# A change to a kernel

A Trainium2 kernel in raw Bass. Each change is traced through the code before it is run; then its result is given, and at the end why.

## The inputs

From the reference program:

~~~python
kernel_name = 'mk_prb_d2_jaxref_r8_26be14'
~~~

The reference program's inputs, by name, type and shape:

~~~text
L0_attn_x: float32 [32, 256, 128]
L0_attn_Wq: float32 [128, 128]
L0_attn_bq: float32 [128]
L0_attn_Wk: float32 [128, 128]
L0_attn_bk: float32 [128]
L0_attn_Wv: float32 [128, 128]
L0_attn_bv: float32 [128]
L0_attn_Wo: float32 [128, 128]
L0_attn_bo: float32 [128]
L0_ffn_gate_w: float32 [8, 128]
L0_ffn_wg: float32 [8, 128, 176]
L0_ffn_wu: float32 [8, 128, 176]
L0_ffn_wd: float32 [8, 176, 128]
L0_ffn_swg: float32 [128, 352]
L0_ffn_swu: float32 [128, 352]
L0_ffn_swd: float32 [352, 128]
L1_attn_Wq: float32 [128, 128]
L1_attn_bq: float32 [128]
L1_attn_Wk: float32 [128, 128]
L1_attn_bk: float32 [128]
L1_attn_Wv: float32 [128, 128]
L1_attn_bv: float32 [128]
L1_attn_Wu: float32 [128, 128]
L1_attn_bu: float32 [128]
L1_attn_Wo: float32 [128, 128]
L1_attn_bo: float32 [128]
L1_attn_scale: float32 [128]
L1_ffn_w_router: float32 [8, 128]
L1_ffn_w1: float32 [8, 128, 512]
L1_ffn_b1: float32 [8, 512]
L1_ffn_w2: float32 [8, 512, 128]
L1_ffn_b2: float32 [8, 128]
~~~

## The kernel

This version passes the check below. Parts that the changes do not touch are left out, as marked.

~~~python
import itertools
from contextlib import ExitStack
import concourse.bass as bass
import numpy as np
from concourse import mybir
from concourse.alu_op_type import AluOpType as ALU
F32 = mybir.dt.float32
I32 = mybir.dt.int32
BF16 = mybir.dt.bfloat16
F32R = mybir.dt.float32r
ACT = mybir.ActivationFunctionType
AX = mybir.AxisListType.X
P = 128
B, S, C = 32, 256, 128
TOK = B * S
NT = TOK // P
GT = 4
NG = NT // GT
ST = 16
NS = NT // ST
GPS = ST // GT
E = 8
K = 2
SLOTS = 256
HALF = SLOTS // P
SUB = 2 * HALF
NHALVES = (K * TOK - E) // SLOTS + E
NTILES = (NHALVES + 1) // 2
# ... lines 29 to 36 left out
H1, D1 = 8, 16
HEADS32 = 32 // D1
ROWTILES = P // 32
F0 = 176
F0P = 192
F0T = F0 - P
# ... lines 43 to 47 left out
NARROW = 32
# ... lines 49 to 56 left out
STATS = ({0: (0, 1, 2, 3), 1: (4, 5), 2: (6, 7), 3: (8, 9), 4: (10,), 5: (11,), 6: (12,), 7: (13, 14), 8: (15,)},
         {n - 5: (n,) for n in range(8, 16)})
COLUMNS = ({s + 1: g for s, g in STATS[0].items()},
           {1: (0, 1, 2, 3), 2: (4, 5), 3: (6, 7), **{n - 4: (n,) for n in range(8, 16)}})
LOGITS = ({s + (2 if s else 1): g for s, g in STATS[0].items()},
          {1: (0, 1, 2, 3), 3: (4, 5), 4: (6, 7), **{n - 3: (n,) for n in range(8, 16)}})
# ... lines 63 to 76 left out
LEAD = 2
STEPS0 = NG + LEAD + 2
STEPS1 = NG + LEAD + 3
NSTAGE, NIN, NOUT, NJOIN, NSIDE = 4, 4, 4, 3, 6
# ... lines 81 to 89 left out
LAST_ADD = {2 * g + 11: g for g in range(13)}
# ... lines 91 to 96 stand in the diff
    return sum(len(g) for s, g in LOGITS[layer].items() if s < step)
# ... lines 98 to 104 stand in the diff
    p = np.arange(P)
    blocks = {
        "ident": np.eye(P),
        "before": p[:, None] < p[None, :],
        "causal": 0.5 * (p[:, None] <= p[None, :]),
# ... lines 110 to 115 stand in the diff
        "number": p[:, None],
        "twice": 2 * (np.arange(NT)[None, :] * P + p[:, None]),
    }
    at, cols = {}, 0
# ... lines 120 to 122 left out
    return np.concatenate([b.astype(np.float32) for b in blocks.values()], axis=1), at
# ... lines 124 to 128 left out
        self.e, self.sem, self.n = engine, sem, 0
# ... lines 130 to 133 left out
def build(nc, t, out):
    const_np, at = constants()
    with ExitStack() as ctx:
        pe, dve, act, pool, sp = nc.tensor, nc.vector, nc.scalar, nc.gpsimd, nc.sync
        def sb(name, shape, dt=F32):
            return ctx.enter_context(nc.sbuf_tensor(name, shape, dt))
        def sem(name):
            return ctx.enter_context(nc.semaphore(name))
# ... lines 142 to 147 left out
        place_of_xT = sb("place_of_xT", [P, NT * P + 16])
# ... lines 149 to 162 stand in the diff
        rstd = sb("rstd", [P, NT])
# ... lines 164 to 168 left out
        logit = [sb(f"logit{i}", [P, ST, E]) for i in range(2)]
# ... lines 170 to 176 left out
        before = [sb(f"before{i}", [P, NG, 8 + E]) for i in range(2)]
# ... lines 178 to 183 left out
        starts_i = [sb(f"starts_i{n}", [P, E], I32) for n in range(2)]
# ... lines 185 to 191 stand in the diff
        ident = const("ident")
        wo1s = w_attn1[:, 4 * C:5 * C]
# ... lines 194 to 207 left out
        a0 = plan_of("a0")
# ... lines 209 to 213 left out
        v0 = [a0(f"v{i}", [P, 512]) for i in range(2)]
        kvT0 = [a0(f"kvT{i}", [P, 2 * P]) for i in range(2)]
        mix0 = [a0(f"mix{i}", [P, 2 * C]) for i in range(2)]
# ... lines 217 to 223 stand in the diff
        w0_hi = a0("w_hi", [P, SPLIT0], F32R)
        w0 = a0("w", [P, W_LAYER0])
        w0_lo = nc.alloc_sbuf_tensor_at("a0_w_lo", [P, SPLIT0], F32R, offset=a0.at[0] - 4 * W_LAYER0)
        a1 = plan_of("a1")
        rows1 = [a1(f"rows{i}", [P, ST, ROW]) for i in range(1, NS)]
        k1 = a1("k", [P, 512])
        a1("gap", [P, NSTAGE * 2 * W0COLS + NIN * SUB * ROW - (NS - 1) * ST * ROW - 512])
        q1 = [a1(f"q{i}", [P, 512]) for i in range(2)]
        e1 = [a1(f"e{i}", [P, 512]) for i in range(2)]
        sq1 = a1("sq", [P, 512])
        uo1 = [a1(f"uo{i}", [P, 512]) for i in range(2)]
        u1 = [a1(f"u{1 - i}", [P, 512]) for i in range(2)][::-1]
        kh1 = [[a1(f"kh{i}{s}", [P, 512]) for s in range(HEADS32)] for i in range(2)]
        th1 = [a1(f"th{i}", [P, 512]) for i in range(2)]
        ktok1 = a1("ktok", [P, 2 * P])
        kv1 = [a1(f"kv{i}", [P, 2 * P]) for i in range(2)]
        en1 = [[a1(f"en{half}{i}", [P, 1024]) for i in range(2)] for half in range(2)]
# ... lines 241 to 243 left out
        x_hi = [ex(f"x_hi{i}", [P, 512], F32R) for i in range(2)]
        x_lo = [ex(f"x_lo{i}", [P, 512], F32R) for i in range(2)]
        tile_out = [ex(f"tile_out{i}", [P, SUB, C]) for i in range(NOUT)]
        w_hi = [ex(f"w_hi{i}", [P, 2, 512], F32R) for i in range(2)]
        hid = [[ex(f"hid{i}{c}", [P, 512]) for c in range(NC1)] for i in range(2)]
        gate_s = [ex(f"gate_s{i}", [P, 512]) for i in range(2)]
        b2o = ex("b2o", [P, 2, C])
# ... lines 251 to 255 left out
        stage = (stage0, stage1)
        w_lo = [[nc.alloc_sbuf_tensor_at(f"ex_w_lo{layer}{i}", [P, 2, (W0COLS, W1COLS)[layer]], F32R, offset=a)
                 for i, a in enumerate(places)] for layer, places in enumerate(stage_at)]
        pair = [ctx.enter_context(nc.psum_tensor(f"pair{i}", [P, 1024], F32)) for i in range(4)]
        bank = [pair[i // 2][:, 512 * (i % 2):512 * (i % 2 + 1)] for i in range(8)]
        x_dma = [sem(f"x_dma{g}") for g in range(NG)]
        const_dma, small_dma, out_dma = sem("const_dma"), sem("small_dma"), sem("out_dma")
        weight0_dma, weight1_dma = sem("weight0_dma"), sem("weight1_dma")
        w0_hi_here, w0_lo_here, xT_hi_here, xT_lo_here = sem("w0_hi_here"), sem("w0_lo_here"), sem("xT_hi_here"), sem("xT_lo_here")
        consts1_made = sem("consts1_made")
        dummy_dma, padding_dma, tails_dma = sem("dummy_dma"), sem("padding_dma"), sem("tails_dma")
        dve_own, act_own, pool_own = sem("dve_own"), sem("act_own"), sem("pool_own")
# ... lines 268 to 273 stand in the diff
        table_made, table_done = sem("table_made"), sem("table_done")
        send_dma = [sem(f"send_dma{i}") for i in range(NS)]
        q0_done, kv0_done, q0_exp, k0_exp, v0_ready = sem("q0_done"), sem("kv0_done"), sem("q0_exp"), sem("k0_exp"), sem("v0_ready")
        q0_ready, k0_ready, state0_done, kvT0_ready = sem("q0_ready"), sem("k0_ready"), sem("state0_done"), sem("kvT0_ready")
        mix0_done, mix0_ready, y0_done, x_att = sem("mix0_done"), sem("mix0_ready"), sem("y0_done"), sem("x_att")
        sg_done, su_done, sh_tanh, sh_s_ready, sh_ready = sem("sg_done"), sem("su_done"), sem("sh_tanh"), sem("sh_s_ready"), sem("sh_ready")
        in_dma = [sem(f"in_dma{i}") for i in range(NIN)]
        stage_dma = [sem(f"stage_dma{i}") for i in range(NSTAGE)]
        ret_dma = [sem(f"ret_dma{i}") for i in range(NOUT)]
        w_hi_here, w_lo_here, x_hi_here, x_lo_here = sem("w_hi_here"), sem("w_lo_here"), sem("x_hi_here"), sem("x_lo_here")
        xt_done, up_done, act_done, hid_ready = sem("xt_done"), sem("up_done"), sem("act_done"), sem("hid_ready")
        down_done, side_ready, out_ready = sem("down_done"), sem("side_ready"), sem("out_ready")
        joined_dma = [sem(f"joined_dma{i}") for i in range(NJOIN)]
# ... lines 287 to 293 stand in the diff
        y1_done, x_new, inv_ready = sem("y1_done"), sem("x_new"), sem("inv_ready")
# ... lines 295 to 301 left out
        def xTg(g):
            return xT[:, GT * g:GT * g + GT, :]
        def flat(ap):
            return ap.rearrange("p a b -> p (a b)")
# ... lines 306 to 312 stand in the diff
            for j in range(i - NOUT + 1, i + 1):
# ... lines 314 to 364 left out
        def tensor_program():
# ... lines 366 to 371 left out
            def logits(layer, groups, b, first=0):
                pe.wait_ge(xT_ready, layer * NG + groups[-1] + 1)
# ... lines 374 to 379 stand in the diff
                pe.matmul(bank[b][:, ST * E:2 * ST * E], ones_bf[:], flat(choice_bf[:]), start=True, stop=True).then_inc(ranks_done, 1)
            def tile_table(layer, b):
                pe.wait_ge(table_made, layer + 1)
                pe.matmul(bank[b][:, 0:160], ones[:], flat(spread[:]), start=True, stop=True).then_inc(table_done, 1)
            def bias_by_token(b, a, n):
                pe.matmul(blocks(bank[b], n), ones_r[:, 0:P], bias[:, a:a + n].unsqueeze(1).to_broadcast([P, 512 // n, n]),
                          start=True, stop=False, skip_group_check=True)
            def bias_by_feature(b, a):
                pe.matmul(bank[b], bias[:, a:a + C], ones_r[:], start=True, stop=False)
# ... lines 389 to 393 left out
            def queries0(g):
# ... lines 395 to 401 stand in the diff
                if g + LEAD > TABLE[0]:
# ... lines 403 to 460 left out
            def columns0(step, k):
                groups = COLUMNS[0].get(step, ())
# ... lines 463 to 470 stand in the diff
            pe.wait_ge(const_dma, 16)
            for n in range(GPS):
# ... lines 473 to 480 left out
            for step in range(LEAD, STEPS0):
                g, e = step - LEAD, step - LEAD - 1
# ... lines 483 to 497 stand in the diff
                    tile_table(0, 0)
                if new:
                    shared_gate(g, 1)
                    keys_values0(g, 1)
# ... lines 502 to 507 stand in the diff
                    shared_up(g, 2)
# ... lines 509 to 514 left out
            def rows_to_columns(layer, n, b):
                i = layer * NTILES + n
# ... lines 517 to 527 stand in the diff
                    pe.matmul(o[:, of_half], wh, x_lo[i % 2][:, of_half], start=False, stop=False)
                    m = pe.matmul(o[:, of_half], wl, x_hi[i % 2][:, of_half], start=False, stop=True)
                return m
            def banks_of_up0(n):
                if n == 0:
                    pe.wait_ge(q0_ready, NG)
# ... lines 534 to 546 left out
            def down0(n):
                if n >= 1:
                    pe.wait_ge(out_ready, n)
# ... lines 550 to 556 stand in the diff
                m.then_inc(down_done, 1)
            def up1(n, c):
                i = NTILES + n
                if c == 0:
                    pe.wait_ge(w_lo_here, i + 1)
                    pe.wait_ge(x_lo_here, i + 1)
                if n >= 1:
                    pe.wait_ge(act_done, 2 * NTILES + NC1 * (n - 1) + c + 1)
                product(bank[c], i, c * P).then_inc(up_done, 1)
            def down1(n):
                i = NTILES + n
                b = 5 + n % 2
# ... lines 569 to 575 stand in the diff
                m.then_inc(down_done, 1)
            def next_layer(n):
                if n in EX_COLUMNS or n in (EX_LOGITS, EX_RANKS):
                    pe.wait_ge(x_lo_here, min(n + 2, NTILES))
# ... lines 580 to 601 left out
            def q_of(g):
# ... lines 603 to 629 stand in the diff
            def state1(g):
# ... lines 631 to 641 stand in the diff
                if i == 0:
# ... lines 643 to 665 left out
            def gather(e, s):
# ... lines 667 to 669 left out
                for tile in range(GT):
# ... lines 671 to 684 stand in the diff
                    m = pe.matmul(bank[2][:, i * C:(i + 1) * C], uo1[y % 2][:, i * P:(i + 1) * P], wo1s, start=True, stop=True)
                m.then_inc(y1_done, 1)
            pe.wait_ge(out_ready, NTILES)
            pe.wait_ge(consts1_made, 1)
            for step in range(LEAD, STEPS1):
                g, e, y = step - LEAD, step - LEAD - 1, step - LEAD - 2
                new, old, last = 0 <= g < NG, 0 <= e < NG, 0 <= y < NG
                if new:
                    q_of(g)
# ... lines 694 to 704 stand in the diff
                if step in RANKS[1]:
                    ranks(1, RANKS[1][step], ranks_bank(1, step))
                if step == TABLE[1]:
# ... lines 708 to 713 stand in the diff
                    u_of(g)
                    if last:
# ... lines 716 to 735 stand in the diff
                        pe.wait_ge(kv1_ready, g + 1)
                    pe.wait_ge(tot_here, y + 1)
# ... lines 738 to 750 left out
        def vector_program():
# ... lines 752 to 879 left out
            def biases(a, b):
                own(dve.tensor_copy(bias[:, a:b], bias_raw[:, a:b]))
                own(dve.tensor_tensor(bias_raw[:, a:b], bias_raw[:, a:b], bias[:, a:b].bitcast(F32), ALU.subtract))
                own(dve.tensor_scalar(bias_raw[:, a:b], bias_raw[:, a:b], const("row")[:, 1:2], None, ALU.mult))
                return dve.scalar_tensor_tensor(bias[:, a:b], bias[:, a:b].bitcast(F32), const("row")[:, 0:1], bias_raw[:, a:b], ALU.mult, ALU.add)
            def constants_once():
                dve.wait_ge(const_dma, 16)
                dve.wait_ge(small_dma, NSMALL * 16)
                dve.tensor_copy(before_bf[:], const("before"))
# ... lines 889 to 894 stand in the diff
                dve.wait_ge(w0_hi_here, 1)
                dve.tensor_scalar(w0[:, SD0:], w0[:, SD0:], 0.5, None, ALU.mult)
                dve.tensor_tensor(w0_lo[:], w0[:, 0:SPLIT0], w0_hi[:].bitcast(F32), ALU.subtract).then_inc(w0_lo_here, 1)
# ... lines 898 to 904 stand in the diff
            def queries0(g):
# ... lines 906 to 908 left out
                dve.scalar_tensor_tensor(q0[g % 2][:], bank[0], bq0p1[:], q0e[:], ALU.add, ALU.max).then_inc(q0_ready, 1)
            def keys0(g, h):
                src = blocks(bank[1 + h], 2 * C)
# ... lines 912 to 973 left out
            def split_weights(layer, n):
# ... lines 975 to 985 stand in the diff
                other, gate1, gate2, gate = (gate_t[i % NSIDE][:, k, :, :] for k in range(4))
                mine = tile_first[layer][:, 2 * n:2 * n + 2].unsqueeze(2).to_broadcast([P, 2, HALF])
# ... lines 988 to 994 left out
                dve.tensor_tensor(gate, gate1, gate2, ALU.add)
                dve.scalar_tensor_tensor(address[i % NSIDE][:], other, 0.0, r[:, :, :, TOK2], ALU.not_equal, ALU.add).then_inc(side_ready, 1)
# ... lines 997 to 1008 stand in the diff
                by_half = o[:].rearrange("p (h s) c -> p h s c", h=2)
                b2 = stage[1][i % NSTAGE][:, :, F1 + NC1 * C + NC1:F1 + NC1 * C + NC1 + C]
                gate = gate_t[i % NSIDE][:, 3, :, :].rearrange("p h s -> p (h s)")
# ... lines 1012 to 1020 stand in the diff
# ... lines 1021 to 1028 left out
            for n in range(NTILES + 1):
# ... lines 1030 to 1040 left out
                for g in EX_SHIFT.get(n, ()):
# ... lines 1042 to 1057 stand in the diff
                dve.wait_ge(u1_tanh, g + 1)
                if g == 1:
                    results_back(dve, NTILES - 1)
                dve.scalar_tensor_tensor(u1[g % 2][:], th1[1][:], 1.0, bank[1], ALU.add, ALU.mult).then_inc(u1_ready, 1)
# ... lines 1062 to 1065 left out
            def mask_energies(e, s):
# ... lines 1067 to 1070 left out
                dve.tensor_tensor(blocks(en1[0][i % 2][:]), blocks(pair[2][:]),
                                  const("causal").unsqueeze(1).to_broadcast([P, 8, P]), ALU.mult).then_inc(en_dve, 1)
            def gated(e):
                dve.wait_ge(av_done, 2 * (e + 1))
# ... lines 1075 to 1083 stand in the diff
                own(dve.tensor_scalar(r[:, 2, :], r[:, 1, :], float(C) ** -0.5, RMS_EPS, ALU.mult, ALU.add))
# ... lines 1085 to 1092 left out
            for step in range(LEAD, STEPS1):
                g, e, y, x = (step - LEAD - i for i in range(4))
                new, old, last = 0 <= g < NG, 0 <= e < NG, 0 <= y < NG
# ... lines 1096 to 1108 stand in the diff
                    values1(g)
# ... lines 1110 to 1142 left out
        def scalar_program():
# ... lines 1144 to 1157 left out
            def columns(layer, g, b):
                act.wait_ge(tr_done, layer * NG + g + 1)
                act.activation(flat(xTg(g)), bank[b], ACT.Copy).then_inc(xT_ready, 1)
            def keep_logits(layer, step):
                groups, b = LOGITS[layer][step], logits_bank(layer, step)
                s, a, n = groups[0] // GPS, GT * (groups[0] % GPS), GT * len(groups)
# ... lines 1164 to 1170 stand in the diff
            def queries0(g):
                act.wait_ge(q0_done, g + 1)
                if g >= 1:
                    act.wait_ge(q0_ready, g)
                own(act.activation(q0e[:], bank[0], ACT.Relu, bias=bq0neg[:], scale=-1.0))
                act.activation(q0e[:], q0e[:], ACT.Exp, scale=-1.0).then_inc(q0_exp, 1)
            def keys0(g, h):
                src = blocks(bank[1 + h], 2 * C)
# ... lines 1179 to 1213 left out
            for step in range(LEAD, STEPS0):
                g, e = step - LEAD, step - LEAD - 1
                new, old = 0 <= g < NG, 0 <= e < NG
# ... lines 1217 to 1222 stand in the diff
                    keep_logits(0, step)
                if len(groups) > 0:
# ... lines 1225 to 1243 left out
            def split_weights(layer, n):
                i = layer * NTILES + n
                u = (2 * F0P, F1)[layer]
# ... lines 1247 to 1271 stand in the diff
            def weigh0(i):
                if i >= NOUT:
# ... lines 1274 to 1280 stand in the diff
            split_weights(0, 0)
# ... lines 1282 to 1304 left out
            def minus_exp(done, g, b, e, ready, said):
# ... lines 1306 to 1319 stand in the diff
                if g >= 1:
                    act.wait_ge(ready, g)
                act.activation(th[:], bank[b], ACT.Tanh, scale=0.5).then_inc(said, 1)
            def keys_by_token(g):
# ... lines 1324 to 1330 stand in the diff
                if i >= 2:
                    act.wait_ge(av_done, i - 1)
                act.activation(en1[1][i % 2][:], pair[3][:], ACT.Copy, scale=0.5).then_inc(en_copied, 1)
            def squares(e):
                act.wait_ge(uo_ready, e + 1)
# ... lines 1336 to 1362 stand in the diff
                    columns(1, n, 1 - k)
                s, names = ROUTE[1].get(step, NO_ROUTE)
# ... lines 1365 to 1468 left out
def kernel(**inputs):
# ... lines 1470 to 1480 left out
    b1 = i["L1_ffn_b1"].reshape(E, NC1, P).transpose(0, 2, 1)
# ... lines 1482 to 1494 stand in the diff
        "w_attn1": np.concatenate([i[f"L1_attn_W{n}"].T for n in "qkvuo"], axis=1),
        "bo1": np.broadcast_to(i["L1_attn_bo"][None, :], (P, C)),
# ... lines 1497 to 1509 left out
~~~

## The check

Each version is built for the chip and then run in the instruction-level simulator with its race detector on. The run must end, and the outputs must be finite and agree with the reference within bounds. A version can fail by a data race, a semaphore race, a deadlock, NaN or inf, wrong values, a read of memory that it has not written, or a refusal by the build. The simulator fills memory that was never written with NaN and refuses most reads of bytes that still belong to an earlier tile.

## Change 1, to the kernel above

~~~diff
--- before.py
+++ after.py
@@ -91,6 +91,8 @@
 LAST_STORE = {2 * g + 13: g for g in range(12)}
 def last_tile(g):
     return min(2 * g + 5, NTILES - 1)
+def halves(n):
+    return 1 if n % NTILES == NTILES - 1 and NHALVES % 2 else 2
 def columns_before(layer, step):
     return sum(len(g) for s, g in COLUMNS[layer].items() if s < step)
 def logits_before(layer, step):
@@ -98,7 +100,11 @@
 def ranks_before(layer, step):
     return sum(s < step for s in RANKS[layer])
 def logits_bank(layer, step):
-    return (4, 6)[layer] if step == 1 else 0
+    return (4, 6)[layer] if step == 1 else (6, 2)[layer]
+def has_sums(layer, step):
+    return step > 1 and (step in LOGITS[layer] or layer == 1 and LEAD + 2 <= step < NG + LEAD + 2)
+def sums_upto(layer, step):
+    return sum(has_sums(m, n) for m in range(layer + 1) for n in range(STEPS1) if m < layer or n <= step)
 def ranks_bank(layer, step):
     return 0 if layer == 0 else 6 if step == 1 else 3
 def constants():
@@ -110,6 +116,7 @@
         "heads0": p[:, None] // D0 == p[None, :] // D0,
         "heads1": 0.5 * (p[:, None] // D1 == p[None, :] // D1),
         "head_of_32": (p[:, None] // D1) % HEADS32 == np.arange(HEADS32)[None, :],
+        "minus_head": -1 * ((p[:, None] // D1) % HEADS32 == np.arange(HEADS32)[None, :]),
         "row": p[:, None] == np.arange(2)[None, :],
         "first": np.broadcast_to(E - np.arange(E), (P, E)),
         "regions": np.broadcast_to(np.arange(E) * REGION, (P, E)),
@@ -149,14 +156,16 @@
         consts = sb("consts", [P, const_np.shape[1]])
         w_attn1 = sb("w_attn1", [P, 5 * C])
         gates = sb("gates", [P, 2, C])
-        cols = sb("cols", [P, 2])
+        cols = sb("cols", [P, 4])
         bo1 = sb("bo1", [P, C])
         ones_bf = sb("ones_bf", [P, P], BF16)
         ones = sb("ones", [P, P])
         before_bf = sb("before_bf", [P, P], BF16)
         bq0p1 = sb("bq0p1", [P, 1])
         bq0neg = sb("bq0neg", [P, 1])
-        bias = sb("bias", [P, 7 * C], F32R)
+        bqk1p1 = sb("bqk1p1", [P, 2])
+        bqk1neg = sb("bqk1neg", [P, 2])
+        bias = sb("bias", [P, 5 * C], F32R)
         ones_r = sb("ones_r", [P, 512], F32R)
         stats_t = sb("stats_t", [P, NT, 6])
         moments = sb("moments", [P, NT, 2])
@@ -185,7 +194,8 @@
         rms = sb("rms", [P, 2, 4, GT])
         gate_t = [sb(f"gate_t{i}", [P, 4, 2, HALF]) for i in range(NSIDE)]
         address = [sb(f"address{i}", [P, 2, HALF], I32) for i in range(NSIDE)]
-        v_heads = [sb(f"v_heads{i}", [P, HEADS32, GT, C]) for i in range(2)]
+        sums_t = sb("sums_t", [P, 3 * P])
+        v_heads = [sb(f"v_heads{i}", [P, GT, ROWTILES, HEADS32 + 1, D1]) for i in range(2)]
         def const(name):
             a, n = at[name]
             return consts[:, a:a + n]
@@ -217,7 +227,7 @@
         sh_s = [a0(f"sh_s{i}", [P, 512]) for i in range(3)]
         sh_h = [[a0(f"sh_h{i}{c}", [P, 512]) for c in range(3)] for i in range(2)]
         pads = a0("pads", [P, E, HALF, ROW])
-        bias_raw = a0("bias_raw", [P, 7 * C])
+        bias_raw = a0("bias_raw", [P, 5 * C])
         pad_addresses = a0("pad_addresses", [P, NPAD, HALF])
         xT_hi = [a0(f"xT_hi{i}", [P, 512], F32R) for i in range(2)]
         xT_lo = [a0(f"xT_lo{i}", [P, 512], F32R) for i in range(2)]
@@ -268,6 +278,7 @@
         consts_made, pads_made = sem("consts_made"), sem("pads_made")
         var_ready, rstd_ready, shift_ready, rows_ready = sem("var_ready"), sem("rstd_ready"), sem("shift_ready"), sem("rows_ready")
         tr_done, xT_ready = sem("tr_done"), sem("xT_ready")
+        sums_done, sums_here = sem("sums_done"), sem("sums_here")
         logits_done, logits_here, chosen, shifted = sem("logits_done"), sem("logits_here"), sem("chosen"), sem("shifted")
         exps_here, ranks_done, ranks_read = sem("exps_here"), sem("ranks_done"), sem("ranks_read")
         placed, planned = sem("placed"), sem("planned")
@@ -287,7 +298,7 @@
         x_joined = sem("x_joined")
         q1_done, k1_done, v1_done, u1_done = sem("q1_done"), sem("k1_done"), sem("v1_done"), sem("u1_done")
         q1_exp, k1_exp, v1_tanh, u1_tanh = sem("q1_exp"), sem("k1_exp"), sem("v1_tanh"), sem("u1_tanh")
-        q1_ready, k1_ready, v1_ready, u1_ready, kh1_ready = sem("q1_ready"), sem("k1_ready"), sem("v1_ready"), sem("u1_ready"), sem("kh1_ready")
+        q1_max, k1_max, q1_ready, v1_ready, u1_ready, kh1_ready = sem("q1_max"), sem("k1_max"), sem("q1_ready"), sem("v1_ready"), sem("u1_ready"), sem("kh1_ready")
         kt_done, ktok_ready, state1_done, kv1_ready = sem("kt_done"), sem("ktok_ready"), sem("state1_done"), sem("kv1_ready")
         en_done, en_copied, en_pool, en_dve, av_done = sem("en_done"), sem("en_copied"), sem("en_pool"), sem("en_dve"), sem("av_done")
         uo_ready, sq_ready, ss_done, tot_here, root_here = sem("uo_ready"), sem("sq_ready"), sem("ss_done"), sem("tot_here"), sem("root_here")
@@ -306,7 +317,7 @@
         def blocks(ap, b=P):
             return ap.rearrange("p (a b) -> p a b", b=b)
         def returns(i):
-            return HALF if i % NTILES == NTILES - 1 and NHALVES % 2 else SUB
+            return HALF * halves(i)
         def returned(i):
             return 16 * sum(returns(j) for j in range(i % NOUT, i + 1, NOUT))
         def results_back(engine, i):
@@ -374,6 +385,20 @@
                 for i, (g, j) in enumerate(itertools.product(groups, range(GT)), GT * first):
                     m = pe.matmul(bank[b][:, E * i:E * i + NARROW], xTg(g)[:, j, :], gates[:, layer, 0:NARROW], start=True, stop=True)
                 m.then_inc(logits_done, len(groups))
+            def by_columns(b, c, w, x):
+                for j in range(GT):
+                    m = pe.matmul(bank[b][NARROW * j:NARROW * (j + 1), c:c + P], w, x[:, j * P:(j + 1) * P], start=True, stop=True)
+                return m
+            def logits_by_columns(layer, step, c):
+                groups = LOGITS[layer][step]
+                pe.wait_ge(xT_ready, layer * NG + groups[-1] + 1)
+                for k, g in enumerate(groups):
+                    m = by_columns(logits_bank(layer, step), c + k * P, gates[:, layer, 0:NARROW], flat(xTg(g)))
+                return m
+            def sums_to_rows(b, c, n):
+                for k in range(n):
+                    m = pe.transpose(bank[b][:, c + k * P:c + (k + 1) * P], sums_t[:, c + k * P:c + (k + 1) * P], ident)
+                return m
             def ranks(layer, s, b):
                 pe.wait_ge(chosen, layer * NS + s + 1)
                 pe.matmul(bank[b][:, 0:ST * E], before_bf[:], flat(choice_bf[:]), start=True, stop=True)
@@ -395,7 +420,6 @@
                 pe.wait_ge(xT_lo_here, g + 1)
                 pe.wait_ge(xT_ready, columns_before(0, g + LEAD))
                 if g >= 1:
-                    pe.wait_ge(logits_here, logits_before(0, g + LEAD))
                     pe.wait_ge(q0_ready, g)
                 if ranks_before(0, g + LEAD):
                     pe.wait_ge(ranks_read, ranks_before(0, g + LEAD))
@@ -463,8 +487,6 @@
                 if k < len(groups):
                     pe.wait_ge(q0_ready, step - LEAD + 1)
                     pe.wait_ge(xT_ready, groups[k])
-                    if logits_before(0, step + 1) > GPS:
-                        pe.wait_ge(logits_here, logits_before(0, step + 1))
                     if ranks_before(0, step + 1):
                         pe.wait_ge(ranks_read, ranks_before(0, step + 1))
                     transposes(0, groups[k], 0)
@@ -483,15 +505,19 @@
                 new, old = 0 <= g < NG, 0 <= e < NG
                 if new:
                     queries0(g)
+                if has_sums(0, step):
+                    if e >= 1:
+                        pe.wait_ge(mix0_ready, e)
+                    logits_by_columns(0, step, 0).then_inc(sums_done, 1)
+                if new:
                     shared_gate(g, 0)
                     shared_up(g, 0)
                     keys_values0(g, 0)
-                if step in LOGITS[0]:
-                    pe.wait_ge(q0_ready, g + 1)
-                    logits(0, LOGITS[0][step], logits_bank(0, step))
+                if has_sums(0, step):
+                    pe.wait_ge(sums_here, sums_upto(0, step))
+                    sums_to_rows(6, 0, len(LOGITS[0][step])).then_inc(logits_done, len(LOGITS[0][step]))
                 if step in RANKS[0]:
                     pe.wait_ge(q0_ready, g + 1)
-                    pe.wait_ge(logits_here, logits_before(0, step + 1))
                     ranks(0, RANKS[0][step], ranks_bank(0, step))
                 if step == TABLE[0]:
                     pe.wait_ge(q0_ready, g + 1)
@@ -502,6 +528,8 @@
                     columns0(step, 0)
                     shared_up(g, 1)
                 if old:
+                    if has_sums(0, step):
+                        pe.wait_ge(logits_here, logits_before(0, step + 1))
                     state0(e)
                 if new:
                     shared_gate(g, 2)
@@ -517,11 +545,11 @@
                 if n >= 1:
                     pe.wait_ge(x_lo_here, i)
                 pe.wait_ge(in_dma[i % NIN], 32 * (i // NIN + 1))
-                for s in range(SUB):
+                for s in range(HALF * halves(n)):
                     m = pe.transpose(bank[b][:, s * P:(s + 1) * P], tile_in[i % NIN][:, s, 0:C], ident)
                 m.then_inc(xt_done, 1)
             def product(o, i, c0):
-                for h in range(2):
+                for h in range(halves(i)):
                     wh, wl = w_hi[i % 2][:, h, c0:c0 + P], w_lo[i // NTILES][i % NSTAGE][:, h, c0:c0 + P]
                     of_half = slice(SLOTS * h, SLOTS * (h + 1))
                     pe.matmul(o[:, of_half], wh, x_hi[i % 2][:, of_half], start=True, stop=False)
@@ -550,7 +578,7 @@
                 else:
                     pe.wait_ge(x_att, NG)
                 pe.wait_ge(hid_ready, 2 * n + 2)
-                for i in range(SUB):
+                for i in range(HALF * halves(n)):
                     for c in range(2):
                         m = pe.matmul(bank[7][:, i * C:(i + 1) * C], hid[n % 2][c][:, i * P:(i + 1) * P],
                                       stage[0][n % NSTAGE][:, i // HALF, 2 * F0P + c * C:2 * F0P + (c + 1) * C], start=(c == 0), stop=(c == 1))
@@ -569,7 +597,7 @@
                 if n >= 2:
                     pe.wait_ge(out_ready, i - 1)
                 pe.wait_ge(act_done, 2 * NTILES + NC1 * n + NC1)
-                for s in range(SUB):
+                for s in range(HALF * halves(n)):
                     for c in range(NC1):
                         m = pe.matmul(bank[b][:, s * C:(s + 1) * C], hid[n % 2][c][:, s * P:(s + 1) * P],
                                       stage[1][i % NSTAGE][:, s // HALF, F1 + c * C:F1 + (c + 1) * C], start=(c == 0), stop=(c == NC1 - 1))
@@ -603,27 +631,25 @@
                 if g >= 1:
                     pe.wait_ge(v1_ready, g)
                 pe.wait_ge(xT_ready, NG + columns_before(1, g + LEAD))
-                pe.wait_ge(logits_here, NG + logits_before(1, g + LEAD))
-                bias_by_feature(0, 3 * C)
-                pe.matmul(bank[0], w_attn1[:, 0:C], flat(xTg(g)), start=False, stop=True).then_inc(q1_done, 1)
+                pe.wait_ge(logits_here, NG + GPS)
+                pe.matmul(bank[0], w_attn1[:, 0:C], flat(xTg(g)), start=True, stop=True).then_inc(q1_done, 1)
             def k_of(g):
                 pe.wait_ge(xT_ready, NG + columns_before(1, g + LEAD))
                 if g >= 1:
                     pe.wait_ge(u1_ready, g)
-                bias_by_feature(1, 4 * C)
-                pe.matmul(bank[1], w_attn1[:, C:2 * C], flat(xTg(g)), start=False, stop=True).then_inc(k1_done, 1)
+                pe.matmul(bank[1], w_attn1[:, C:2 * C], flat(xTg(g)), start=True, stop=True).then_inc(k1_done, 1)
             def v_of(g):
-                pe.wait_ge(q1_ready, g + 1)
-                bias_by_token(0, 5 * C, C)
+                pe.wait_ge(q1_max, g + 1)
+                bias_by_token(0, 3 * C, C)
                 for i in range(GT):
                     m = pe.matmul(bank[0][:, C * i:C * (i + 1)], xTg(g)[:, i, :], w_attn1[:, 2 * C:3 * C], start=False, stop=True, skip_group_check=True)
                 m.then_inc(v1_done, 1)
             def u_of(g):
-                pe.wait_ge(k1_ready, g + 1)
-                bias_by_feature(1, 6 * C)
+                pe.wait_ge(k1_max, g + 1)
+                bias_by_feature(1, 4 * C)
                 pe.matmul(bank[1], w_attn1[:, 3 * C:4 * C], flat(xTg(g)), start=False, stop=True).then_inc(u1_done, 1)
             def keys_by_token(g):
-                pe.wait_ge(k1_ready, g + 1)
+                pe.wait_ge(k1_max, g + 1)
                 for h in range(2):
                     m = pe.transpose(bank[2][:, h * P:(h + 1) * P], k1[:, 2 * h * P:(2 * h + 1) * P], ident)
                 m.then_inc(kt_done, 1)
@@ -631,11 +657,8 @@
                 pe.wait_ge(ktok_ready, g + 1)
                 pe.wait_ge(v1_ready, g + 1)
                 for h in range(2):
-                    for s in range(HEADS32):
-                        def head_columns(a):
-                            return a.rearrange("p (n s d) -> p n s d", s=HEADS32, d=D1)[:, :, s, :]
-                        m = pe.matmul(head_columns(bank[2][:, h * P:(h + 1) * P]), ktok1[:, h * P:(h + 1) * P],
-                                      head_columns(v_heads[g % 2][:, s, 2 * h, :]), start=True, stop=True)
+                    m = pe.matmul(bank[2][:, h * P:(h + 1) * P].rearrange("p (n s d) -> p n s d", s=HEADS32, d=D1),
+                                  ktok1[:, h * P:(h + 1) * P], v_heads[g % 2][:, 2 * h, :, 0:HEADS32 + 1:2, :], start=True, stop=True)
                 m.then_inc(state1_done, 1)
             def energies(e, s):
                 i = 2 * e + s
@@ -671,14 +694,9 @@
                     for j in range(ROWTILES):
                         c = ((j % 2) * GT + tile) * P
                         m = pe.matmul(bank[3][32 * j:32 * j + 32, tile * P:(tile + 1) * P],
-                                      v_heads[e % 2][:, s, tile, 32 * j:32 * j + 32], en1[j // 2][i % 2][:, c:c + P],
+                                      v_heads[e % 2][:, tile, j, s:s + 2, :].rearrange("p s d -> p (s d)"), en1[j // 2][i % 2][:, c:c + P],
                                       start=False, stop=(s == HEADS32 - 1 and tile == GT - 1), skip_group_check=True)
                 m.then_inc(av_done, 1)
-            def squares(y):
-                pe.wait_ge(sq_ready, y + 1)
-                for i in range(GT):
-                    m = pe.matmul(bank[2][:, i * P:i * P + NARROW], sq1[:, i * P:(i + 1) * P], ones[:, 0:NARROW], start=True, stop=True)
-                m.then_inc(ss_done, 1)
             def output1(y):
                 pe.wait_ge(uo_ready, y + 1)
                 for i in range(GT):
@@ -694,11 +712,16 @@
                     k_of(g)
                 if old:
                     energies(e, 0)
-                if last:
+                if has_sums(1, step):
                     pe.wait_ge(kv1_ready, min(g, NG))
                     if y >= 1:
                         pe.wait_ge(x_new, y)
-                    squares(y)
+                    if step in LOGITS[1]:
+                        m = logits_by_columns(1, step, P)
+                    if last:
+                        pe.wait_ge(sq_ready, y + 1)
+                        m = by_columns(2, 0, ones[:, 0:NARROW], sq1[:])
+                    m.then_inc(sums_done, 1)
                 if step in RANKS[1] or step == TABLE[1]:
                     pe.wait_ge(sq_ready, y + 1)
                     pe.wait_ge(uo_ready, y + 1)
@@ -708,6 +731,12 @@
                     tile_table(1, 3)
                 if new:
                     v_of(g)
+                if has_sums(1, step):
+                    pe.wait_ge(sums_here, sums_upto(1, step))
+                    if last:
+                        sums_to_rows(2, 0, 1).then_inc(ss_done, 1)
+                    if step in LOGITS[1]:
+                        sums_to_rows(2, P, len(LOGITS[1][step])).then_inc(logits_done, len(LOGITS[1][step]))
                 if old:
                     energies(e, 1)
                 if new:
@@ -716,20 +745,18 @@
                         pe.wait_ge(tot_here, y + 1)
                     elif g >= 1:
                         pe.wait_ge(kv1_ready, g)
+                    if step in LOGITS[1]:
+                        pe.wait_ge(logits_here, NG + logits_before(1, step + 1))
                     keys_by_token(g)
                 if old:
                     from_state(e)
                     gather(e, 0)
-                if step in LOGITS[1]:
-                    pe.wait_ge(v1_ready, g + 1)
-                    logits(1, LOGITS[1][step], logits_bank(1, step))
                 if new:
                     state1(g)
                 for k, n in enumerate(COLUMNS[1].get(step, ())):
                     pe.wait_ge(u1_ready, g + 1)
                     if k == 1:
                         pe.wait_ge(v1_ready, g + 1)
-                        pe.wait_ge(logits_here, NG + logits_before(1, step + 1))
                     transposes(1, n, 1 - k)
                 if last:
                     if new:
@@ -889,6 +916,8 @@
                 dve.tensor_copy(ends[:, 0, :], const("regions"))
                 dve.tensor_scalar(bq0p1[:], cols[:, 0:1], 1.0, None, ALU.add)
                 dve.tensor_scalar(bq0neg[:], cols[:, 0:1], -1.0, None, ALU.mult)
+                dve.tensor_scalar(bqk1p1[:], cols[:, 2:4], 1.0, None, ALU.add)
+                dve.tensor_scalar(bqk1neg[:], cols[:, 2:4], -1.0, None, ALU.mult)
                 dve.tensor_scalar(ones_r[:], consts[:, 0:512], 0.0, 1.0, ALU.mult, ALU.add)
                 biases(0, 3 * C).then_inc(consts_made, 1)
             def weights_once():
@@ -898,7 +927,7 @@
             def next_layer_once():
                 dve.wait_ge(weight1_dma, 32)
                 own(dve.tensor_scalar(wo1s, wo1s, cols[:, 1:2], 0.5, ALU.mult, ALU.mult))
-                biases(3 * C, 7 * C).then_inc(consts1_made, 1)
+                biases(3 * C, 5 * C).then_inc(consts1_made, 1)
             def split_columns(g):
                 dve.wait_ge(xT_hi_here, g + 1)
                 dve.tensor_tensor(xT_lo[g % 2][:], flat(xTg(g)), xT_hi[g % 2][:].bitcast(F32), ALU.subtract).then_inc(xT_lo_here, 1)
@@ -975,11 +1004,13 @@
                 i = layer * NTILES + n
                 u = (2 * F0P, F1)[layer]
                 dve.wait_ge(w_hi_here, i + 1)
-                dve.tensor_tensor(w_lo[layer][i % NSTAGE][:, :, 0:u], stage[layer][i % NSTAGE][:, :, 0:u], w_hi[i % 2][:, :, 0:u].bitcast(F32), ALU.subtract).then_inc(w_lo_here, 1)
+                k = halves(n)
+                dve.tensor_tensor(w_lo[layer][i % NSTAGE][:, 0:k, 0:u], stage[layer][i % NSTAGE][:, 0:k, 0:u], w_hi[i % 2][:, 0:k, 0:u].bitcast(F32), ALU.subtract).then_inc(w_lo_here, 1)
             def split_rows(layer, n, b):
                 i = layer * NTILES + n
                 dve.wait_ge(x_hi_here, i + 1)
-                dve.tensor_tensor(x_lo[i % 2][:], bank[b], x_hi[i % 2][:].bitcast(F32), ALU.subtract).then_inc(x_lo_here, 1)
+                a = slice(0, SLOTS * halves(n))
+                dve.tensor_tensor(x_lo[i % 2][:, a], bank[b][:, a], x_hi[i % 2][:, a].bitcast(F32), ALU.subtract).then_inc(x_lo_here, 1)
             def side(layer, n):
                 i = layer * NTILES + n
                 r = tile_in[i % NIN][:].rearrange("p (h s) c -> p h s c", h=2)
@@ -997,12 +1028,13 @@
             def hidden0(n, c):
                 b = 3 * (n % 2)
                 k = (P, F0T)[c]
-                up = bank[b + 1][0:P, :] if c == 0 else bank[b + 2][64:64 + F0T, :]
+                a = slice(0, SLOTS * halves(n))
+                up = bank[b + 1][0:P, a] if c == 0 else bank[b + 2][64:64 + F0T, a]
                 dve.wait_ge(act_done, 2 * n + c + 1)
                 dve.wait_ge(up_done, 3 * n + 2 + c)
                 if n >= 2:
                     dve.wait_ge(down_done, n - 1)
-                dve.tensor_tensor(hid[n % 2][c][0:k, :], gate_s[c][0:k, :], up, ALU.mult).then_inc(hid_ready, 1)
+                dve.tensor_tensor(hid[n % 2][c][0:k, a], gate_s[c][0:k, a], up, ALU.mult).then_inc(hid_ready, 1)
             def weigh1(n):
                 i = NTILES + n
                 o = tile_out[i % NOUT]
@@ -1012,9 +1044,10 @@
                 dve.wait_ge(ret_dma[i % NOUT], returned(i - NOUT))
                 dve.wait_ge(down_done, i + 1)
                 own(dve.tensor_tensor(b2o[:], b2, bo1[:].unsqueeze(1).to_broadcast([P, 2, C]), ALU.add))
-                own(dve.tensor_tensor(by_half, blocks(bank[5 + n % 2], C).rearrange("p (h s) c -> p h s c", h=2),
-                                      b2o[:].unsqueeze(2).to_broadcast([P, 2, HALF, C]), ALU.add))
-                dve.tensor_tensor(o[:], o[:], gate.unsqueeze(2).to_broadcast([P, SUB, C]), ALU.mult).then_inc(out_ready, 1)
+                k = halves(n)
+                own(dve.tensor_tensor(by_half[:, 0:k], blocks(bank[5 + n % 2], C).rearrange("p (h s) c -> p h s c", h=2)[:, 0:k],
+                                      b2o[:, 0:k].unsqueeze(2).to_broadcast([P, k, HALF, C]), ALU.add))
+                dve.tensor_tensor(o[:, 0:HALF * k], o[:, 0:HALF * k], gate[:, 0:HALF * k].unsqueeze(2).to_broadcast([P, HALF * k, C]), ALU.mult).then_inc(out_ready, 1)
             def collect(layer, g):
                 n = layer * NG + g
                 j = joined[n % NJOIN]
@@ -1042,16 +1075,16 @@
                     shifts(1, g)
                 for name in EX_ROUTE.get(n, ""):
                     routing[name](1, 0)
-            def elu(exp, g, b, e, dst, ready):
+            def elu_plus_one(exp, g, b, e, dst, ready):
                 dve.wait_ge(exp, g + 1)
-                dve.scalar_tensor_tensor(dst[:], e[:], -1.0, bank[b], ALU.add, ALU.max).then_inc(ready, 1)
+                dve.scalar_tensor_tensor(dst[:], bank[b], bqk1p1[:, b:b + 1], e[:], ALU.add, ALU.max).then_inc(ready, 1)
             def values1(g):
                 dve.wait_ge(v1_tanh, g + 1)
                 if g >= 2:
                     dve.wait_ge(av_done, 2 * (g - 1))
                 for s in range(HEADS32):
-                    dst, t_s, z_s = (a.rearrange("p (n s d) -> p n s d", s=HEADS32, d=D1)[:, :, s, :]
-                                     for a in (v_heads[g % 2][:, s, :, :].rearrange("p i c -> p (i c)"), th1[0][:], bank[0]))
+                    t_s, z_s = (a.rearrange("p (n s d) -> p n s d", s=HEADS32, d=D1)[:, :, s, :] for a in (th1[0][:], bank[0]))
+                    dst = v_heads[g % 2][:].rearrange("p i n s d -> p (i n) s d")[:, :, 2 * s, :]
                     m = dve.scalar_tensor_tensor(dst, t_s, 1.0, z_s, ALU.add, ALU.mult)
                 m.then_inc(v1_ready, 1)
             def units1(g):
@@ -1075,9 +1108,6 @@
                 if e >= 2:
                     dve.wait_ge(y1_done, e - 1)
                 dve.tensor_tensor(uo1[e % 2][:], bank[3], u1[e % 2][:], ALU.mult).then_inc(uo_ready, 1)
-            def totals(y):
-                dve.wait_ge(ss_done, y + 1)
-                dve.tensor_copy(rms[:, y % 2, 0, :], blocks(bank[2])[:, :, 0]).then_inc(tot_here, 1)
             def inverse_rms(y):
                 r = rms[:, y % 2, :, :]
                 dve.wait_ge(root_here, y + 1)
@@ -1096,13 +1126,11 @@
                 if 0 <= x < NG:
                     add_attention1(x)
                 if new:
-                    elu(q1_exp, g, 0, e1[0], q1[g % 2], q1_ready)
+                    elu_plus_one(q1_exp, g, 0, e1[0], q1[g % 2], q1_max)
                 if old:
                     mask_energies(e, 0)
                 if new:
-                    elu(k1_exp, g, 1, e1[1], k1, k1_ready)
-                if last:
-                    totals(y)
+                    elu_plus_one(k1_exp, g, 1, e1[1], k1, k1_max)
                 for n in STATS[1].get(step - 1, ()):
                     shifts(1, n)
                 if new:
@@ -1164,7 +1192,15 @@
                 act.wait_ge(logits_done, layer * NG + groups[-1] + 1)
                 if layer * NS + s >= 2:
                     act.wait_ge(chosen, layer * NS + s - 1)
-                act.activation(logit[s % 2][:, a:a + n, :], blocks(bank[b][:, 0:E * n], E), ACT.Copy).then_inc(logits_here, len(groups))
+                if step == 1:
+                    src = blocks(bank[b][:, 0:E * n], E)
+                else:
+                    c = P * layer
+                    src = blocks(bank[b][:, c:c + NARROW * n], NARROW)[:, :, 0:E]
+                act.activation(logit[s % 2][:, a:a + n, :], src, ACT.Copy).then_inc(logits_here, len(groups))
+            def keep_sums(layer, step, a, b):
+                act.wait_ge(sums_done, sums_upto(layer, step))
+                act.activation(sums_t[:, a:b], bank[logits_bank(layer, step)][:, a:b], ACT.Copy).then_inc(sums_here, 1)
             def exponentials(layer, s):
                 act.wait_ge(shifted, layer * NS + s + 1)
                 act.activation(score[:], score[:], ACT.Exp).then_inc(exps_here, 1)
@@ -1217,6 +1253,9 @@
                 groups = COLUMNS[0].get(step, ())
                 if new:
                     queries0(g)
+                if has_sums(0, step):
+                    keep_sums(0, step, 0, P * len(LOGITS[0][step]))
+                if new:
                     shared_tanh(g, 0)
                     keys0(g, 0)
                 if step in LOGITS[0]:
@@ -1247,25 +1286,28 @@
                 act.wait_ge(stage_dma[i % NSTAGE], 32 * (i // NSTAGE + 1))
                 if n >= 2:
                     act.wait_ge(up_done, 3 * (n - 1) if layer == 0 else 3 * NTILES + NC1 * (n - 1))
-                act.activation(w_hi[i % 2][:, :, 0:u], stage[layer][i % NSTAGE][:, :, 0:u], ACT.Copy).then_inc(w_hi_here, 1)
+                k = halves(n)
+                act.activation(w_hi[i % 2][:, 0:k, 0:u], stage[layer][i % NSTAGE][:, 0:k, 0:u], ACT.Copy).then_inc(w_hi_here, 1)
             def split_rows(layer, n, b):
                 i = layer * NTILES + n
                 act.wait_ge(xt_done, i + 1)
-                act.activation(x_hi[i % 2][:], bank[b], ACT.Copy).then_inc(x_hi_here, 1)
+                a = slice(0, SLOTS * halves(n))
+                act.activation(x_hi[i % 2][:, a], bank[b][:, a], ACT.Copy).then_inc(x_hi_here, 1)
             def silu(n, c):
                 b = 3 * (n % 2)
                 k = (P, F0T)[c]
                 act.wait_ge(up_done, 3 * n + 1 + 2 * c)
                 if n >= 1:
                     act.wait_ge(hid_ready, 2 * (n - 1) + c + 1)
-                act.activation(gate_s[c][0:k, :], bank[b + 2 * c][0:k, :], ACT.Silu).then_inc(act_done, 1)
+                a = slice(0, SLOTS * halves(n))
+                act.activation(gate_s[c][0:k, a], bank[b + 2 * c][0:k, a], ACT.Silu).then_inc(act_done, 1)
             def gelu(n, c):
                 i = NTILES + n
                 b1 = F1 + NC1 * C + c
                 act.wait_ge(up_done, 3 * NTILES + NC1 * n + c + 1)
                 if c == 0 and n >= 2:
                     act.wait_ge(down_done, i - 1)
-                for h in range(2):
+                for h in range(halves(n)):
                     of_half = slice(SLOTS * h, SLOTS * (h + 1))
                     m = act.activation(hid[n % 2][c][:, of_half], bank[c][:, of_half], ACT.Gelu, bias=stage[1][i % NSTAGE][:, h, b1:b1 + 1])
                 m.then_inc(act_done, 1)
@@ -1274,7 +1316,7 @@
                     act.wait_ge(ret_dma[i % NOUT], returned(i - NOUT))
                 act.wait_ge(side_ready, i + 1)
                 act.wait_ge(down_done, i + 1)
-                for s in range(SUB):
+                for s in range(HALF * halves(i)):
                     m = act.activation(tile_out[i % NOUT][:, s, :], bank[7][:, s * C:(s + 1) * C], ACT.Copy,
                                        scale=gate_t[i % NSIDE][:, 3, s // HALF, s % HALF:s % HALF + 1])
                 m.then_inc(out_ready, 1)
@@ -1306,14 +1348,17 @@
                 act.wait_ge(done, g + 1)
                 if g >= 1:
                     act.wait_ge(ready, g)
-                own(act.activation(e[:], bank[b], ACT.Relu, scale=-1.0))
+                own(act.activation(e[:], bank[b], ACT.Relu, bias=bqk1neg[:, b:b + 1], scale=-1.0))
                 act.activation(e[:], e[:], ACT.Exp, scale=-1.0).then_inc(said, 1)
+            def queries1(g):
+                act.wait_ge(q1_max, g + 1)
+                act.activation(q1[g % 2][:], q1[g % 2][:], ACT.Copy, bias=-1.0).then_inc(q1_ready, 1)
             def heads1(g):
-                act.wait_ge(k1_ready, g + 1)
+                act.wait_ge(k1_max, g + 1)
                 if g >= 2:
                     act.wait_ge(en_done, 2 * (g - 1))
                 for s in range(HEADS32):
-                    m = act.activation(kh1[g % 2][s][:], k1[:], ACT.Copy, scale=const("head_of_32")[:, s:s + 1])
+                    m = act.activation(kh1[g % 2][s][:], k1[:], ACT.Identity, bias=const("minus_head")[:, s:s + 1], scale=const("head_of_32")[:, s:s + 1])
                 m.then_inc(kh1_ready, 1)
             def tanh1(done, g, b, th, ready, said):
                 act.wait_ge(done, g + 1)
@@ -1324,7 +1369,7 @@
                 act.wait_ge(kt_done, g + 1)
                 if g >= 1:
                     act.wait_ge(state1_done, g)
-                act.activation(ktok1[:], bank[2][:, 0:2 * P], ACT.Copy).then_inc(ktok_ready, 1)
+                act.activation(ktok1[:], bank[2][:, 0:2 * P], ACT.Copy, bias=-1.0).then_inc(ktok_ready, 1)
             def copy_energies(e, s):
                 i = 2 * e + s
                 act.wait_ge(en_done, i + 1)
@@ -1336,27 +1381,35 @@
                 if e >= 1:
                     act.wait_ge(ss_done, e)
                 act.activation(sq1[:], bank[3], ACT.Square).then_inc(sq_ready, 1)
+            def totals(y):
+                act.wait_ge(ss_done, y + 1)
+                act.activation(rms[:, y % 2, 0, :], blocks(bank[2][:, 0:P], NARROW)[:, :, 0], ACT.Copy).then_inc(tot_here, 1)
             for step in range(LEAD, STEPS1):
                 g, e, y = step - LEAD, step - LEAD - 1, step - LEAD - 2
                 new, old, last = 0 <= g < NG, 0 <= e < NG, 0 <= y < NG
                 if new:
-                    minus_exp(q1_done, g, 0, e1[0], q1_ready, q1_exp)
+                    minus_exp(q1_done, g, 0, e1[0], q1_max, q1_exp)
                 if last:
                     squares(y)
                 if old:
                     copy_energies(e, 0)
-                if new:
-                    minus_exp(k1_done, g, 1, e1[1], k1_ready, k1_exp)
+                if has_sums(1, step):
+                    keep_sums(1, step, 0 if last else P, P * (1 + len(LOGITS[1].get(step, ()))))
+                if new:
+                    minus_exp(k1_done, g, 1, e1[1], k1_max, k1_exp)
                     tanh1(v1_done, g, 0, th1[0], v1_ready, v1_tanh)
+                if last:
+                    totals(y)
+                if step in LOGITS[1]:
+                    keep_logits(1, step)
                 if old:
                     copy_energies(e, 1)
                 if new:
+                    queries1(g)
                     tanh1(u1_done, g, 1, th1[1], u1_ready, u1_tanh)
                     keys_by_token(g)
                 for n in COLUMNS[1].get(step, ()):
                     normalise(1, n)
-                if step in LOGITS[1]:
-                    keep_logits(1, step)
                 if new:
                     heads1(g)
                 for k, n in enumerate(COLUMNS[1].get(step, ())):
@@ -1482,13 +1535,13 @@
     b2 = np.broadcast_to(i["L1_ffn_b2"][:, None, :], (E, P, C))
     experts1 = np.concatenate([i["L1_ffn_w1"], w2, b1, b2], axis=2)
     swd = padded_rows(i["L0_ffn_swd"], 3 * P)
-    bias = np.concatenate([i[f"L0_attn_b{n}"] for n in "kvo"] + [i[f"L1_attn_b{n}"] for n in "qkvu"])[None, :]
+    bias = np.concatenate([i[f"L0_attn_b{n}"] for n in "kvo"] + [i[f"L1_attn_b{n}"] for n in "vu"])[None, :]
     arrays = {
         "x": i["L0_attn_x"].reshape(TOK, C),
         "consts": constants()[0],
         "pad_addresses": np.broadcast_to(padding_addresses(), (P, NPAD, HALF)),
         "gates": np.stack([padded(i["L0_ffn_gate_w"].T, C), padded(i["L1_ffn_w_router"].T, C)], axis=1),
-        "cols": np.stack([i["L0_attn_bq"], i["L1_attn_scale"]], axis=1),
+        "cols": np.stack([i["L0_attn_bq"], i["L1_attn_scale"], i["L1_attn_bq"], i["L1_attn_bk"]], axis=1),
         "bias": padded_rows(np.concatenate([bias, bias], axis=0), P),
         "w0": np.concatenate([*(i[f"L0_attn_W{n}"].T for n in "qkv"), padded(i["L0_ffn_swg"], FSP), padded(i["L0_ffn_swu"], FSP),
                               i["L0_attn_Wo"].T, swd[0:P], swd[P:2 * P], swd[2 * P:3 * P]], axis=1),
~~~

### Trace

1. The diff, hunk by hunk.
- `halves(n)`: NHALVES = (16384−8)//256+8 = 71, NTILES = 36, so tile 35 has one half.
- `logits_bank` after step 1: bank 6 (layer 0), bank 2 (layer 1); new `has_sums`, `sums_upto`.
- Constant `minus_head`; `cols` 4 wide; `bqk1p1`, `bqk1neg`; `bias` 5C; `sums_t` [P, 384]; `v_heads` [P,4,4,3,16].
- Semaphores `sums_done`, `sums_here`, `q1_max`, `k1_max`.
- PE: `by_columns`, `sums_to_rows`; `logits_here` waits leave `queries0`, `columns0`, ranks, and one is added before `state0`; expert loops use `halves`; q/k bias matmuls go; `state1`, `gather` re-indexed; `squares` becomes `by_columns(2, 0, ...)`.
- DVE: half slices, `elu_plus_one`, `values1` writes slot 2s, `totals` leaves.
- ACT: `keep_sums`, `queries1`, −1 biases, `totals`.
- Host: `bias`, `cols` repacked.

2. Counts. Layer 0 has sums at steps 3 to 10 (8 steps); LOGITS[0] = {1:(0..3), 3:(4,5), 4:(6,7), 5:(8,9), 6:(10), … 9:(13,14), 10:(15)}. Layer 1 has sums at steps 3 to 19. PE and ACT each increment once per such step: layer 0 step 3 waits for 1, layer 1 step 3 for 9, step 19 for 25. With two groups layer 1 uses columns 128 to 384, which fits `sums_t` and the bank.

3. Layout. `by_columns` puts expert e of tile j on partition 32j+e, tokens along columns, at start partitions 0/32/64/96. After the transpose, column c+128k+32j+e holds it, which is what `blocks(bank[b][:, c:c + NARROW * n], NARROW)[:, :, 0:E]` reads with c = 128·layer. With `ones[:, 0:NARROW]` the same path gives the sums of squares, read at columns 0, 32, 64, 96 by `totals`.

4. Bank 6, layer 0. Step 3, e = 0: no wait on `mix0_ready`, and state0(0) comes later. Step 4, e = 1: waits `mix0_ready` ≥ 1, which by name follows the readers of state and mix for e = 0; those bodies are left out. `sums_to_rows` waits `sums_here`; `state0(e)` waits `logits_here` ≥ `logits_before(0, step + 1)` = 6 at step 3, 16 at step 10, so each ACT read ends before the next PE write. `sums_t` is rewritten at step 4 after `sums_done` 2, carried by a matmul behind step 3's transposes; the Trainium skill, PSUM — Partial Sum Buffer, states that matmuls complete in program order. Bank 0 no longer holds logits, so the dropped waits guard nothing.

5. Can layer 0 lock? `logits_by_columns` at step 3 needs `xT_ready` ≥ 6; COLUMNS[0][2] = (4,5) are copied in step 2. ACT runs `queries0`, `keep_sums`, `shared_tanh`, `keys0`, `keep_logits`, the same order as PE produces them. No cycle appears in the printed lines.

6. Bank 2, layer 1. Step 3: y = −1, `kv1_ready` ≥ 1 follows state1(0); `keys_by_token(1)` waits `logits_here` ≥ 16+6 = 22, reached by `keep_logits(1, 3)`. Step 4: `kv1_ready` ≥ 2, `sq_ready` ≥ 1; two `sums_to_rows` follow `sums_here`. ACT `totals` waits only `ss_done` ≥ 1 and reads columns 0 to 127 while the second `sums_to_rows(2, P, 2)` may still write columns 128 to 383 of the same bank, on all quadrants. The PSUM page states that two engines on one bank and quadrant collide even at disjoint columns. ACT runs `tanh1(v1_done…)` before `totals`, but `v_of(g)` precedes both transposes on PE, so no wait covers the logit transposes. This is a possible bank conflict at steps 4 to 12.

7. Is the window real? `ss_done` rises when the first transpose completes; one or two more transposes follow immediately. ACT reaches `totals` after `keep_sums`, two activations of `minus_exp` over 512 columns and a `tanh1`, which take far longer than three transposes. In time the accesses seldom overlap, yet no semaphore orders them: `k1_done` and `v1_done` come from matmuls issued before `sums_to_rows`. The bytes are disjoint, so only bank-level checking sees it.

8. Remaining bank 2 uses. Next-step writes after `output1`: `x_new` ≥ y covers the DVE read. At steps 18 and 19 `output1` waits `tot_here` ≥ y+1. `keep_sums` against earlier writes is closed by `sums_done`; its 0:128 part is written by the squares whenever `last` holds.

9. q and k values. ACT forms exp(−relu(−x−b)) = exp(min(x+b,0)); DVE takes max(x+b+1, e) = elu+1, since for z<0 exp(z) ≥ z+1. `queries1`, `ktok1` subtract 1; `kh1` = h·(k+1) − h = h·k. `q1_max` guards `queries1`; `q1_ready` is still raised for the energies, whose waits are left out. The next write of `q1[g % 2]` is at g+2, behind `q1_exp` and `q1_done`, which follow energies(g) on PE. Dropping the bias matmuls also drops nothing but `bias` reads; offsets 3C and 4C match host order k, v, o, v, u. `bqk1*` are written before `consts_made` on DVE; ACT reads them many DVE-raised semaphores later.

10. `v_heads`. `values1` writes slots 0 and 2; `state1` reads `0:3:2`, both written. `gather` reads `s:s + 2`: (head 0, slot 1) for s = 0, (slot 1, head 1) for s = 1, so slot 1 must be zero. No printed line writes it. The old `gather` read 32 columns of which `values1` wrote 16, so a clearing of `v_heads` exists in lines left out, and the diff does not touch it; its form is not guessed at here.

11. `k1` reuse. DVE's write at g+1 follows `k1_exp`, raised by ACT after `heads1(g)` and after `k1_done`, which trails the transposes of `k1` on PE. The reads are finished by then.

12. ACT cycles in layer 1. `keep_sums` needs `sums_done`, which needs `sq_ready` (ACT, earlier) and `kv1_ready`. `v_of` needs `q1_max` ← `q1_exp`, earlier. `minus_exp(k1…)` follows `keep_sums` while PE waits `sums_here` only after `v_of`. `copy_energies(e, 1)` follows `keep_logits`, and PE issues `energies(e, 1)` after the transposes. `queries1(g)` waits `q1_max`, already raised. `q_of` waiting for `logits_here` ≥ 20 matches step 1's four groups.

13. Half tile. For n = 35, `HALF * halves` = 2 and `SLOTS * halves` = 256 are applied alike to transposes, splits, products, silu, gelu, down and weigh; `returns` is still 2. Semaphore counts per tile are unchanged. `b2o` reads both halves of `stage`, loaded as before. Space grows little: `v_heads` shrinks by 2 KiB in total, `sums_t` adds 1.5 KiB, `bias` loses 1 KiB.

14. Weighing. Values, counts and layouts agree. The one unordered place is `totals` against the logit transposes in bank 2: disjoint bytes, separated in time by three long activations, so a possible conflict, not a certain one. The same-byte risks, `keep_sums` and `keep_logits` on banks 2 and 6, are closed by `pe.wait_ge(sums_here, sums_upto(1, step))` and the `logits_here` waits. The forecast is a pass, with a bank conflict the likeliest failure.

Verdict before the run: it passes the check (chance of passing: 57 in 100).

### Result

The version failed with a data race.

~~~text
PsumBankConflict: PSUM bank conflict (core 0): Activation READ(pair1) and the earlier PE WRITE(pair1) both use PSUM bank 2, partitions 0-31, and nothing orders them: the earlier instruction is PE instruction #2332 and engine Activation is only synchronized with PE instructions through #2330.
Prior Instruction I-7746 :  PE Matmult out=[dt.float32@pair1_set+256:[[1024, 128], [1, 128]]] in=[dt.float32@consts_set:[[727, 128], [1, 128]], dt.float32@sums_t_set+256:[[384, 128], [1, 128]]] start_tensor_calc=True stop_tensor_calc=True is_transpose=True tile_size=(128, 128) tile_position=(0, 0)  update:S[logits_done]+=2
Current Instruction I-16902 : ACT Activation wait:S[ss_done]>=1 out=[dt.float32@rms_set:[[32, 128], [1, 4]]] in=[dt.float32@pair1_set:[[1024, 128], [32, 4]], 0, 1, 0] func=ActivationFunctionType.Copy  update:S[tot_here]++1
~~~

## Trying a fix

Step 6 found this. The message's PE instruction #2332 writes `pair1` from column 256 and raises `logits_done` by 2; the Activation is `totals`, whose wait `ss_done` >= 1 covers PE only through #2330. The repair must make `ss_done` follow all these transposes; reordering PE's two calls does so.

~~~diff
--- before.py
+++ after.py
@@ -734,8 +734,8 @@
                 if has_sums(1, step):
                     pe.wait_ge(sums_here, sums_upto(1, step))
+                    if step in LOGITS[1]:
+                        sums_to_rows(2, P, len(LOGITS[1][step])).then_inc(logits_done, len(LOGITS[1][step]))
                     if last:
                         sums_to_rows(2, 0, 1).then_inc(ss_done, 1)
-                    if step in LOGITS[1]:
-                        sums_to_rows(2, P, len(LOGITS[1][step])).then_inc(logits_done, len(LOGITS[1][step]))
                 if old:
                     energies(e, 1)
~~~

Each `ss_done` now comes after the logit transposes of its step, so `totals` reads bank 2 with no PE write open, and `keep_logits` follows it on ACT. `keys_by_token` still waits for `tot_here` and `logits_here`. Counts and space stay as they were, no wait is added and none stands between the two swapped calls, so no new cycle arises. The remaining risk is a later fault that the stop at step 4 hid, such as the left-out readers of `rms` or the half tile of layer 1. Chance of passing: 83 in 100.

The patched version passed the check.

The run confirms the patched version in the simulator, with the race detector on; it was not run on a chip. The patch cures the fault: in steps 4 to 12 `totals` can start only after the logit transposes of its step and the transpose of the sums of squares; the next transposes into bank 2, in `keys_by_token`, wait for `tot_here`. It gives up only the overlap of `totals` with the logit transposes, which the bank rule forbids, and keeps every part of the change. The text before the run says that the repair must make `ss_done` follow all these transposes; that is too strict. A wait in `totals` for the `logits_done` count of its step would also order the pair.

## Why change 1 failed

The rule, in the Trainium skill, PSUM — Partial Sum Buffer, is that two engines on one bank and quadrant must be ordered even at disjoint columns. In the earlier kernel `totals` ran on DVE and the logits of these steps went to bank 0, so no logit transpose shared its bank.

That page reports a collision error and wrong reads on trn2 when such accesses overlap. Nothing in the failing version prevents the overlap; no chip run is shown.

The trace in hindsight. Step 6 found the exact pair, and its range of steps 4 to 12 holds, since LOGITS[1] has steps 1, 3, 4 and 5 to 12.

Steps 7 and 14 then discounted it: "In time the accesses seldom overlap" and "a possible conflict, not a certain one". They assumed that likely timing and disjoint bytes would decide the result. The check counts a PSUM bank conflict that nothing orders as a race, and step 7 itself said "no semaphore orders them".

The timing claim was also unchecked: `minus_exp` and `tanh1` wait on `k1_done` and `v1_done`, which bound nothing about the later transposes.

Step 13 has a slip. It says "Space grows little", but its own figures (2 KiB and 1 KiB less, 1.5 KiB more) give a fall of 1.5 KiB; the space still fits. The trace named no second fault, and the run of the patched version showed none.

To carry over. When a change packs two results into one PSUM bank, check that each reader on another engine is ordered, by a wait on one side or the other, against every PE write into the bank and quadrants that it reads, not only against the write of its own columns. An unordered pair of accesses by two engines to one bank and quadrant is a fault, however wide the time gap looks.
